# A change to a kernel

A Trainium2 kernel in Tile. Each change is traced through the code before it is run; then its result is given, and at the end why.

## The inputs

The reference program's inputs, by name, type and shape:

~~~text
x: float32 [8, 100, 1024]
ctx_2048: float32 [8, 722, 1024]
L0_attn_Wq: float32 [1024, 1024]
L0_attn_Wk: float32 [1024, 1024]
L0_attn_Wv: float32 [1024, 2048]
L0_attn_Wg: float32 [1024, 2048]
L0_attn_Wo: float32 [2048, 1024]
L0_attn_g_norm_weight: float32 [256]
L0_xattn_wq: float32 [1024, 2048]
L0_xattn_wk: float32 [1024, 512]
L0_xattn_wv: float32 [1024, 512]
L0_xattn_wo: float32 [2048, 1024]
L0_xattn_wk_ctx: float32 [1024, 512]
L0_xattn_wv_ctx: float32 [1024, 512]
L0_xattn_q_norm_w: float32 [128]
L0_xattn_k_norm_w: float32 [128]
L0_ffn_w_gate: float32 [4096, 1024]
L0_ffn_w_up: float32 [4096, 1024]
L0_ffn_w_down: float32 [1024, 4096]
~~~

## The kernel

This version passes the check below.

~~~python
import math
import concourse.bass as bass
import concourse.tile as tile
from concourse import bass_isa, mybir
from concourse.masks import make_identity
from concourse._compat import with_exitstack
F32 = mybir.dt.float32
FR = mybir.dt.float32r
AF = mybir.ActivationFunctionType
ALU = mybir.AluOpType
PSUM = bass.MemoryType.PSUM
DRAM = bass.MemoryType.DRAM
RED = bass_isa.ReduceOp
P = 128
B, T, D = 8, 100, 1024
NB = 4
N = NB * T
KT = D // P
QT = KT // 2
SC, SH = 722, 362
SN = [SH, SC - SH]
NC = 7
ORDER = (6, 5, 0, 1, 2, 3, 4)
C5 = SC - 5 * P
R6 = SC + T - 6 * P
NH1 = 8
NKV = 4
NHID = 32
GRP = 8
CUT = 5 * T
NEG = -1.0e30
LN_EXP = "natural_log_exp_and_others"
@with_exitstack
def decoder_layer(ctx, tc, xT, cT, w1, wo1, w2, wo2, wc, w3, wd, gw, qw, kw, trig, dec, mask, out):
    nc = tc.nc
    def sbuf(name, bufs, side=None):
        return tc.tile_pool(name=name, bufs=bufs, side=side, reuse_waits="tile")
    cp = ctx.enter_context(sbuf("const", 1))
    wp = ctx.enter_context(sbuf("wp", 1))
    dr = ctx.enter_context(tc.tile_pool(name="dr", bufs=1, space=DRAM))
    ps = ctx.enter_context(tc.tile_pool(name="ps", bufs=1, space=PSUM))
    banks = {"a": 3, "s": 4, "v": 1}
    def bank(tag):
        return ps.tile([P, 512], F32, tag=tag, name=tag, bufs=banks[tag])
    def f32(ap):
        return ap.bitcast(F32)
    def bt(ap):
        return ap.rearrange("p (b t) -> p b t", b=NB)
    def split(dst, src):
        split2(dst[:, 0], dst[:, 1], src)
    def split2(hi, lo, src):
        nc.scalar.copy(hi, src)
        nc.vector.tensor_tensor(lo, src, f32(hi), ALU.subtract)
    def load_w(src):
        st = wp.tile([P, KT * P], F32, tag="wst", name="wst", bufs=3)
        nc.sync.dma_start(out=st, in_=src)
        w = wp.tile([P, 2, KT * P], FR, tag="w", name="w", bufs=4)
        split(w, st)
        return w
    def load_ws(i):
        w = wp.tile([P, 2, KT * P], FR, tag="w", name="w", bufs=4)
        nc.sync.dma_start(out=f32(w), in_=f32(wcd[i]))
        return w
    def mm3(acc, lh, ll, rh, rl, start, stop):
        nc.tensor.matmul(acc, lh, rh, start=start, stop=False)
        nc.tensor.matmul(acc, lh, rl, start=False, stop=False)
        nc.tensor.matmul(acc, ll, rh, start=False, stop=stop)
    def pairs(ps):
        return ps[:, :4 * T].rearrange("p (b l t) -> p b l t", b=2, l=2)
    def mm_sum(acc, lh, ll, r):
        nc.tensor.matmul(acc, lh, r, start=True, stop=False)
        nc.tensor.matmul(acc[:, 0], ll, r[:, 0], start=False, stop=True)
    def fold(pool, dst, acc):
        n = acc.shape[0]
        t = pool.tile([P, 2, T], F32, tag="fold", name="fold")[0:n]
        nc.scalar.copy(t, acc[:, :, 1])
        nc.vector.tensor_tensor(dst, acc[:, :, 0], t, ALU.add)
    def mmw(acc, w, k, rh, rl, start, stop):
        c = slice(k * P, (k + 1) * P)
        mm3(acc, w[:, 0, c], w[:, 1, c], rh, rl, start, stop)
    turn = [0]
    def acc_tag():
        turn[0] += 1
        return "aaasss"[turn[0] % 6]
    def proj(w, z, n=N, tag="a"):
        acc = bank(tag)[:, :n]
        for k in range(KT):
            t = z[k // QT]
            mmw(acc, w, k, t[:, 0, k % QT, :n], t[:, 1, k % QT, :n], k == 0, k == KT - 1)
        return acc
    def ln_exp():
        tc.keep_in_program_order(nc.scalar.preload_act_table_set(LN_EXP))
    def inv_root(pool, ss, eps, n=N):
        r = pool.tile([P, n], F32, tag="r0", name="r0")
        nc.scalar.activation(r, ss, AF.Ln, bias=eps)
        nc.scalar.activation(r, r, AF.Exp, scale=-0.5)
        q = pool.tile([P, n], F32, tag="r1", name="r1")
        nc.scalar.activation(q, r, AF.Square)
        nc.vector.scalar_tensor_tensor(q, ss, eps, q, ALU.add, ALU.mult)
        nc.vector.scalar_tensor_tensor(q, q, 3.0, r, ALU.subtract, ALU.mult)
        return q
    def all_red(pool, x, tag, op=RED.add):
        y = pool.tile([P, N], F32, tag=tag, name=tag)
        nc.gpsimd.partition_all_reduce(y, x, P, op)
        return y
    def rope(pool, acc, cosw, sinw):
        t1 = pool.tile([P, N], F32, tag="t1", name="t1")
        t2 = pool.tile([P, N], F32, tag="t2", name="t2")
        a = bt(acc)
        h = P // 2
        nc.vector.tensor_tensor(bt(t1), a, cosw[:, None, :].to_broadcast([P, NB, T]), ALU.mult)
        nc.vector.tensor_tensor(bt(t2[0:h]), a[h:P], sinw[h:P, None, :].to_broadcast([h, NB, T]), ALU.mult)
        nc.vector.tensor_tensor(bt(t2[h:P]), a[0:h], sinw[0:h, None, :].to_broadcast([h, NB, T]), ALU.mult)
        nc.vector.tensor_tensor(t1, t1, t2, ALU.add)
        return t1
    def tokens_first(pool, acc):
        vt = pool.tile([P, N], F32, tag="vt", name="vt", bufs=1)
        nc.scalar.copy(vt, acc)
        tr = bank("s")
        for b in range(NB):
            nc.tensor.transpose(tr[0:T, b * P:(b + 1) * P], vt[:, b * T:(b + 1) * T], ident)
        return tr[0:T]
    o1d = dr.tile([NH1, P, 2, 2, 2, N], FR, name="o1d")
    qd = dr.tile([NKV, 4, P, B, 2, T], FR, name="qd")
    kd = dr.tile([NKV, P, B, 2, T], FR, name="kd")
    vd = dr.tile([NKV, T, B, 2, P], FR, name="vd")
    o2d = dr.tile([B, P, NKV, 4, 2, T], FR, name="o2d")
    zd = dr.tile([2, P, KT, N], F32, name="zd")
    zd2 = dr.tile([2, P, KT, N], F32, name="zd2")
    wcd = dr.tile([2 * NKV, P, 2, KT * P], FR, name="wcd")
    bigpool = sbuf("big", 2 * KT // QT)
    bp = bigpool.__enter__()
    def big(shape):
        return bp.tile(shape, FR, tag="big", name="big")
    ident = cp.tile([P, P], F32, name="ident")
    make_identity(nc, ident)
    onem = cp.tile([P, P], F32, name="onem")
    nc.vector.memset(onem, 1.0 / D)
    def const(v, name):
        t = cp.tile([P, 1], F32, name=name)
        nc.vector.memset(t, v)
        return t
    eps_ln = const(1e-5, "eps_ln")
    eps_o = const(256e-5, "eps_o")
    eps_k = const(128e-6, "eps_k")
    rks = []
    for i in range(2):
        rk = cp.tile([P, 6], F32, name=f"rk{i}")
        nc.vector.memset(rk, 1.0)
        rks.append(rk)
    msk = cp.tile([P, 2, T], F32, name="msk")
    wts = cp.tile([P, 4], F32, name="wts")
    gws = cp.tile([P, 2], F32, name="gws")
    kws = cp.tile([P, 1], F32, name="kws")
    tq = cp.tile([P, 2, T], F32, name="tq")
    tk = cp.tile([P, 2, T], F32, name="tk")
    def load_constants(p):
        trg = p.tile([P, 4, T], F32, name="trg", bufs=1)
        dcy = p.tile([T, NH1, T], F32, name="dcy", bufs=1)
        nc.sync.dma_start(out=trg, in_=trig)
        nc.sync.dma_start(out=dcy, in_=dec)
        nc.sync.dma_start(out=msk, in_=mask)
        nc.sync.dma_start(out=wts[:, 0:2], in_=gw)
        nc.sync.dma_start(out=wts[:, 2:3], in_=qw)
        nc.sync.dma_start(out=wts[:, 3:4], in_=kw)
        nc.vector.tensor_scalar(gws, wts[:, 0:2], -8.0, None, ALU.mult)
        nc.vector.tensor_scalar(kws, wts[:, 3:4], -0.5 * math.sqrt(P), None, ALU.mult)
        nc.vector.tensor_scalar(tq, trg[:, 2:4], wts[:, 2:3], None, ALU.mult)
        nc.vector.tensor_scalar(tk, trg[:, 2:4], wts[:, 3:4], None, ALU.mult)
        return trg, dcy
    def out_proj(half, w, load_o, res, yp, ybufs, p, zp, dst):
        og = load_o(half)
        y = yp.tile([P, KT, N], F32, tag="y", name="y", bufs=ybufs)
        s1 = p.tile([P, N], F32, tag="s1", name="s1", bufs=2)
        first = 4 if half == 0 else 1
        for ms in [range(first)] + [[m] for m in range(first, KT)]:
            accs = [bank(("aaasaaaa", "sssaaass")[half][m])[:, :N] for m in ms]
            for c in range(2):
                for m, acc in zip(ms, accs):
                    wt = load_w(w[m, c])
                    for k in range(KT):
                        kt = c * KT + k
                        rh, rl = og(kt)
                        a = acc if len(rh.shape) == 2 else bt(acc)
                        mmw(a, wt, k, rh, rl, kt == 0, kt == 2 * KT - 1)
            for m, acc in zip(ms, accs):
                rs = yp.tile([P, N], F32, tag="rs", name="rs", bufs=2)
                nc.sync.dma_start(out=rs, in_=res[half, :, m])
                nc.vector.tensor_tensor(y[:, m], acc, rs, ALU.add)
                add_up(s1, y, m)
        z = [zp.tile([P, 2, QT, N], FR, tag="z", name="z") for _ in range(2)]
        norm(y, s1, p, lambda m: dst[half, :, m], z, idle_pe=half == 1)
        return z
    def add_up(s1, y, m):
        if m > 0:
            nc.vector.tensor_tensor(s1, y[:, 0] if m == 1 else s1, y[:, m], ALU.add)
    def norm(y, s1, p, dst, z=None, idle_pe=False):
        n = y.shape[2]
        mean = bank("s")[:, :n]
        nc.tensor.matmul(mean, onem, s1, start=True, stop=True)
        var = bank("v")[:, :n]
        s2 = None
        for m in range(KT):
            nc.vector.tensor_tensor(y[:, m], y[:, m], mean, ALU.subtract)
            sq = p.tile([P, n], F32, tag="sq", name="sq", bufs=2)
            nc.scalar.activation(sq, y[:, m], AF.Square)
            if idle_pe:
                nc.tensor.matmul(var, onem, sq, start=m == 0, stop=m == KT - 1)
            elif m == 0:
                s2 = sq
            else:
                s3 = p.tile([P, n], F32, tag="s2", name="s2", bufs=2)
                nc.vector.tensor_tensor(s3, s2, sq, ALU.add)
                s2 = s3
        if not idle_pe:
            nc.tensor.matmul(var, onem, s2, start=True, stop=True)
        vs = p.tile([P, n], F32, tag="vs", name="vs")
        nc.scalar.copy(vs, var)
        r = inv_root(p, vs, eps_ln, n)
        for m in range(KT):
            nc.vector.scalar_tensor_tensor(y[:, m], y[:, m], -0.5, r, ALU.mult, ALU.mult)
            if z is not None:
                split(z[m // QT][:, :, m % QT], y[:, m])
            nc.sync.dma_start(out=dst(m), in_=y[:, m])
    with sbuf("l1", 2) as p:
        x = []
        for half in range(2):
            z = [big([P, 2, QT, N]) for _ in range(2)]
            if half == 0:
                w0 = load_w(w1[0, 0])
            for k in range(0, KT, 2):
                xs = p.tile([P, 2, N], F32, tag="xs", name="xs", bufs=4)
                nc.sync.dma_start(out=xs, in_=xT[half, :, k:k + 2])
                for i in range(2):
                    split(z[k // QT][:, :, k % QT + i], xs[:, i])
            if half == 0:
                trg, dcy = load_constants(p)
            x.append(z)
        for h in range(NH1):
            qk = [[None, None], [None, None]]
            for i in range(2):
                w = w0 if h == 0 and i == 0 else load_w(w1[h, i])
                for half in range(2):
                    t = rope(p, proj(w, x[half]), trg[:, 2 * i], trg[:, 2 * i + 1])
                    d = p.tile([P, NB, 2, T], FR, tag=f"qk{i}", name="qk")
                    split2(d[:, :, 0], d[:, :, 1], bt(t))
                    qk[i][half] = d
            v = [[None, None], [None, None]]
            for blk in range(2):
                w = load_w(w1[h, 2 + blk])
                for half in range(2):
                    tr = tokens_first(p, proj(w, x[half]))
                    vv = p.tile([T, 2, NB * P], FR, tag=f"v{blk}", name="vv")
                    split(vv, tr)
                    v[half][blk] = vv
            oo, sq = [[None, None], [None, None]], [[None, None], [None, None]]
            for half in range(2):
                q, k = qk[0][half], qk[1][half]
                pf = p.tile([T, NB, T], F32, tag="pf", name="pf")
                for b in range(0, NB, 2):
                    s = pairs(bank("v")[0:T])
                    for i in range(2):
                        mm_sum(s[:, i], k[:, b + i, 0], k[:, b + i, 1], q[:, b + i])
                    fold(p, pf[:, b:b + 2], s)
                nc.vector.tensor_tensor(pf, pf, dcy[:, h, None, :].to_broadcast([T, NB, T]), ALU.mult)
                pp = p.tile([T, NB, 2, T], FR, tag="pp", name="pp")
                split2(pp[:, :, 0], pp[:, :, 1], pf)
                for blk in range(2):
                    vv = v[half][blk]
                    ot = p.tile([P, N], F32, tag=f"ot{blk}", name="ot")
                    for b in range(0, NB, 2):
                        o = pairs(bank("s"))
                        for i in range(2):
                            e = slice((b + i) * P, (b + i + 1) * P)
                            mm_sum(o[:, i], vv[:, 0, e], vv[:, 1, e], pp[:, b + i])
                        fold(p, bt(ot)[:, b:b + 2], o)
                    s_ = p.tile([P, N], F32, tag=f"sq{blk}", name="sq")
                    nc.scalar.activation(s_, ot, AF.Square)
                    oo[half][blk] = ot
                    sq[half][blk] = s_
                nc.vector.tensor_tensor(sq[half][0], sq[half][0], sq[half][1], ALU.add)
            w = load_w(wc[h])
            nc.sync.dma_start(out=f32(wcd[h]), in_=f32(w))
            wg = [load_w(w1[h, 4 + blk]) for blk in range(2)]
            g = [[None, None], [None, None]]
            for half in range(2):
                for blk in range(2):
                    gs = p.tile([P, N], F32, tag=f"g{blk}", name="gs")
                    nc.scalar.activation(gs, proj(wg[blk], x[half]), AF.Silu)
                    g[half][blk] = gs
            ln_exp()
            for half in range(2):
                r = inv_root(p, all_red(p, sq[half][0], "ss"), eps_o)
                for blk in range(2):
                    t = oo[half][blk]
                    nc.vector.scalar_tensor_tensor(t, t, gws[:, blk:blk + 1], r, ALU.mult, ALU.mult)
                    nc.vector.tensor_tensor(t, t, g[half][blk], ALU.mult)
                    of = p.tile([P, 2, N], FR, tag="of", name="of")
                    split(of, t)
                    nc.sync.dma_start(out=f32(o1d[h, :, half, blk]), in_=f32(of))
    def load_o1(half):
        t = [big([P, 2, 2, 2, N]) for _ in range(4)]
        for h in range(NH1):
            nc.sync.dma_start(out=f32(t[h // 2][:, h % 2]), in_=f32(o1d[h, :, half]))
        return lambda k: (t[k // 4][:, k // 2 % 2, k % 2, 0], t[k // 4][:, k // 2 % 2, k % 2, 1])
    z1pool = sbuf("z1", 4)
    z1p = z1pool.__enter__()
    with sbuf("ln1", 1) as p:
        z1 = [out_proj(half, wo1, load_o1, xT, p, 2, p, z1p, zd) for half in range(2)]
    kapool = sbuf("ka", 2, "right")
    ka = kapool.__enter__()
    with sbuf("l2", 2) as p:
        for kv in range(NKV):
            for i0, i1 in ((0, 4), (4, 6)) if kv == 0 else ((0, 2), (2, 4), (4, 6)):
                ws = [load_w(w2[kv, i]) for i in range(i0, i1)]
                for half in range(2):
                    bs = slice(half * NB, (half + 1) * NB)
                    for i in range(i0, i1):
                        acc = proj(ws[i - i0], z1[half], tag=acc_tag())
                        if i == 5:
                            tr = tokens_first(p, acc).rearrange("p (b d) -> p b d", b=NB)
                            vs = p.tile([T, NB, 2, P], FR, tag="vs", name="vs", bufs=1)
                            split2(vs[:, :, 0], vs[:, :, 1], tr)
                            nc.sync.dma_start(out=f32(vd[kv, :, bs]), in_=f32(vs))
                            continue
                        sq = p.tile([P, N], F32, tag="sq", name="sq")
                        nc.scalar.activation(sq, acc, AF.Square)
                        ss = all_red(p, sq, "ss")
                        tb = tq if i < 4 else tk
                        t = rope(p, acc, tb[:, 0], tb[:, 1])
                        r = inv_root(p, ss, eps_k)
                        nc.vector.scalar_tensor_tensor(
                            t, t, -0.5 if i < 4 else -0.5 * math.sqrt(P), r, ALU.mult, ALU.mult)
                        d = p.tile([P, NB, 2, T], FR, tag="d", name="d", bufs=3)
                        split2(d[:, :, 0], d[:, :, 1], bt(t))
                        nc.sync.dma_start(out=f32(qd[kv, i, :, bs] if i < 4 else kd[kv, :, bs]), in_=f32(d))
    z1pool.__exit__(None, None, None)
    y2pool = sbuf("y2", 1)
    y2p = y2pool.__enter__()
    with sbuf("cx", 2) as p, sbuf("c1", 1) as p1:
        for b in range(B):
            cz = []
            for hf in range(2):
                n = SN[hf]
                z = [big([P, 2, QT, SH]) for _ in range(2)]
                for k in range(0, KT, 2):
                    cs = wp.tile([P, KT * P], F32, tag="wst", name="cs", bufs=3)
                    cs = cs[:, :2 * n].rearrange("p (k n) -> p k n", k=2)
                    nc.sync.dma_start(out=cs, in_=cT[b, :, k:k + 2, hf * SH:hf * SH + n])
                    split(z[k // QT][:, :, k % QT:k % QT + 2, :n], cs)
                cz.append(z)
            for kv in range(NKV):
                kall = ka.tile([P, 2, SC + T], FR, tag="kall", name="kall")
                nc.sync.dma_start(out=f32(kall[:, :, SC:]), in_=f32(kd[kv, :, b]))
                vall = p.tile([P, NC, 2, P], FR, tag="vall", name="vall")
                nc.sync.dma_start(out=f32(vall[C5:P, 5]), in_=f32(vd[kv, 0:P - C5, b]))
                nc.sync.dma_start(out=f32(vall[0:R6, 6]), in_=f32(vd[kv, P - C5:T, b]))
                q = p.tile([P, 4, 2, T], FR, tag="q", name="q")
                nc.sync.dma_start(out=f32(q).rearrange("p h l t -> p h (l t)"),
                                  in_=f32(qd[kv, :, :, b]).rearrange("h p l t -> p h (l t)"))
                wk, wv = load_ws(2 * kv), load_ws(2 * kv + 1)
                sq = ka.tile([P, SC], F32, tag="ksq", name="ksq", bufs=1)
                ss = ka.tile([P, 6 * P], F32, tag="kss", name="kss", bufs=1)
                nc.gpsimd.memset(ss[:, SC:], 1.0)
                for hf in range(2):
                    n, at = SN[hf], slice(hf * SH, hf * SH + SN[hf])
                    acc = proj(wk, cz[hf], n)
                    nc.scalar.activation(sq[:, at], acc, AF.Square)
                    nc.gpsimd.partition_all_reduce(ss[:, at], sq[:, at], P, RED.add)
                    nc.scalar.activation(kall[:, 0, at], acc, AF.Copy, scale=kws)
                    nc.vector.scalar_tensor_tensor(kall[:, 1, at], acc, kws, f32(kall[:, 0, at]), ALU.mult, ALU.subtract)
                vt = p.tile([P, SC], F32, bufs=1, tag="cvt", name="cvt")
                for hf in range(2):
                    nc.scalar.copy(vt[:, hf * SH:hf * SH + SN[hf]], proj(wv, cz[hf], SN[hf]))
                for c0, c1, rows in ((0, 3, P), (3, 5, P), (5, 6, C5)):
                    tr = bank("s")
                    for c in range(c0, c1):
                        nc.tensor.transpose(tr[0:rows, (c - c0) * P:(c - c0 + 1) * P], vt[:, c * P:c * P + rows], ident)
                    src = tr[0:rows, 0:(c1 - c0) * P].rearrange("p (c d) -> p c d", d=P)
                    split2(vall[0:rows, c0:c1, 0], vall[0:rows, c0:c1, 1], src)
                row = dr.tile([6, P], F32, tag="row", name="row", bufs=2)
                nc.sync.dma_start(out=row.rearrange("c p -> (c p)")[None, :], in_=ss[0:1])
                rr = p.tile([P, 6], F32, tag="rr", name="rr")
                with nc.allow_non_contiguous_dma("a row turned into a column"):
                    nc.sync.dma_start(out=rr, in_=row.rearrange("c p -> p c"))
                r0 = p.tile([P, 6], F32, tag="rr0", name="rr0")
                nc.scalar.activation(r0, rr, AF.Ln, bias=eps_k)
                nc.scalar.activation(r0, r0, AF.Exp, scale=-0.5)
                r1 = p.tile([P, 6], F32, tag="rr1", name="rr1")
                nc.vector.tensor_tensor(r1, r0, r0, ALU.mult)
                nc.vector.scalar_tensor_tensor(r1, rr, eps_k, r1, ALU.add, ALU.mult)
                rk = rks[kv % 2]
                nc.vector.scalar_tensor_tensor(rk[:, 0:5], r1[:, 0:5], 3.0, r0[:, 0:5], ALU.subtract, ALU.mult)
                nc.vector.scalar_tensor_tensor(rk[0:C5, 5:6], r1[0:C5, 5:6], 3.0, r0[0:C5, 5:6], ALU.subtract, ALU.mult)
                s = p1.tile([P, NC, N], F32, tag="s", name="s")
                mx = p.tile([P, N], F32, tag="mx", name="mx")
                for j, c in enumerate(ORDER):
                    rows = R6 if c == 6 else P
                    sp = bank("s")[0:rows, :N]
                    kh, kl = (kall[:, i, c * P:c * P + rows] for i in range(2))
                    mm3(sp.rearrange("p (h t) -> p h t", h=4), kh, kl, q[:, :, 0], q[:, :, 1], True, True)
                    sc = s[0:rows, j]
                    if c >= 5:
                        nc.vector.scalar_tensor_tensor(
                            bt(sc), bt(sp), rk[:, 5:6] if c == 5 else 1.0,
                            msk[0:rows, c - 5, None, :].to_broadcast([rows, 4, T]), ALU.mult, ALU.add)
                    else:
                        nc.scalar.activation(sc, sp, AF.Copy, scale=rk[:, c:c + 1])
                        nc.vector.tensor_tensor(mx, s[:, 1] if j == 2 else mx, sc, ALU.max)
                    if j == 2:
                        nc.vector.tensor_tensor(mx[0:R6], mx[0:R6], s[0:R6, 0], ALU.max)
                mb = all_red(p, mx, "mb", RED.max)
                ph = p1.tile([P, NC, N], FR, tag="ph", name="ph")
                pl = p1.tile([P, NC, N], FR, tag="pl", name="pl")
                sm = p.tile([P, N], F32, tag="mx", name="sm")
                for j0, j1, rows in ((0, 1, R6), (1, 3, P), (3, 5, P), (5, 7, P)):
                    e = s[0:rows, j0:j1]
                    nc.vector.tensor_tensor(e, e, mb[0:rows, None, :].to_broadcast([rows, j1 - j0, N]), ALU.subtract)
                    nc.scalar.activation(e, e, AF.Exp)
                    split2(ph[0:rows, j0:j1], pl[0:rows, j0:j1], e)
                    for j in range(max(j0, 2), j1):
                        nc.vector.tensor_tensor(sm, s[:, 1] if j == 2 else sm, s[:, j], ALU.add)
                    if j0 == 1:
                        nc.vector.tensor_tensor(sm[0:R6], sm[0:R6], s[0:R6, 0], ALU.add)
                sb = all_red(p, sm, "mb")
                ov = bank("v")[:, :N]
                for j, c in enumerate(ORDER):
                    rows = R6 if c == 6 else P
                    mm3(ov, vall[0:rows, c, 0], vall[0:rows, c, 1], ph[0:rows, j], pl[0:rows, j], j == 0, j == NC - 1)
                r = p.tile([P, N], F32, bufs=1, tag="r0", name="r0")
                nc.scalar.activation(r, sb, AF.Ln)
                nc.scalar.activation(r, r, AF.Exp, scale=-1.0)
                nc.vector.tensor_tensor(sb, sb, r, ALU.mult)
                nc.vector.scalar_tensor_tensor(r, sb, 2.0, r, ALU.subtract, ALU.mult)
                of = p.tile([P, N], F32, bufs=1, tag="ofs", name="ofs")
                nc.vector.scalar_tensor_tensor(of, ov, -1.0, r, ALU.mult, ALU.mult)
                oh = p.tile([P, 4, 2, T], FR, bufs=1, tag="oh", name="oh")
                split2(oh[:, :, 0], oh[:, :, 1], bt(of))
                nc.sync.dma_start(out=f32(o2d[b, :, kv]), in_=f32(oh))
    def load_o2(half):
        t = [big([P, NB, 4, 2, T]) for _ in range(NKV)]
        for g in range(NKV):
            nc.sync.dma_start(
                out=f32(t[g]).rearrange("p b h l t -> p b (h l t)"),
                in_=f32(o2d[half * NB:(half + 1) * NB, :, g]).rearrange("b p h l t -> p b (h l t)"))
        return lambda k: (t[k // 4][:, :, k % 4, 0], t[k // 4][:, :, k % 4, 1])
    kapool.__exit__(None, None, None)
    z2p = ctx.enter_context(sbuf("z2", 4, "right"))
    with sbuf("lnp2", 1) as p:
        z2 = [out_proj(half, wo2, load_o2, zd, y2p, 1, p, z2p, zd2) for half in range(2)]
    y2pool.__exit__(None, None, None)
    bigpool.__exit__(None, None, None)
    with sbuf("ff", 2) as p, sbuf("ln3", 1) as lnp:
        y2 = p.tile([P, KT, 2 * N], F32, name="y2", bufs=1)
        for gr in range(NHID // GRP):
            hid = []
            step = 2 if gr == 0 else 1
            for i0 in range(0, GRP, step):
                ws = [(load_w(w3[gr * GRP + i, 0]), load_w(w3[gr * GRP + i, 1])) for i in range(i0, i0 + step)]
                hid += [p.tile([P, 2, 2 * N], FR, tag="hd", name="hd", bufs=GRP + 1) for _ in ws]
                for half in range(2):
                    at = slice(half * N, (half + 1) * N)
                    for hd, (wg, wu) in zip(hid[-step:], ws):
                        ag, au = (proj(w, z2[half], tag=acc_tag()) for w in (wg, wu))
                        gs = p.tile([P, N], F32, tag="gs", name="gs")
                        nc.scalar.activation(gs, ag, AF.Silu)
                        nc.vector.tensor_tensor(gs, gs, au, ALU.mult)
                        split(hd[:, :, at], gs)
            last = gr == NHID // GRP - 1
            if last:
                ln_exp()
            parts = [(0, N), (N, 2 * N)]
            for part in ([[(0, CUT)], [(CUT, 2 * N)]] if last else [parts]):
                s1 = lnp.tile([P, part[0][1] - part[0][0]], F32, tag="s1", name="s1", bufs=2) if last else None
                for m in range(KT):
                    w = load_w(wd[gr, m])
                    for a, e in part:
                        acc = bank(acc_tag())[:, :e - a]
                        for k in range(GRP):
                            mmw(acc, w, k, hid[k][:, 0, a:e], hid[k][:, 1, a:e], k == 0, k == GRP - 1)
                        y = y2[:, m, a:e]
                        rs = y
                        if gr == 0:
                            rs = p.tile([P, N], F32, tag="rs", name="rs")
                            nc.sync.dma_start(out=rs, in_=zd2[a // N, :, m])
                        nc.vector.tensor_tensor(y, rs, acc, ALU.add)
                        if last:
                            add_up(s1, y2[:, :, a:e], m)
                if last:
                    norm(y2[:, :, a:e], s1, lnp, lambda m: out[:, m, a:e], idle_pe=a > 0)
def _chunks(w, n):
    import numpy as np
    K, M = w.shape
    a = w.reshape(K // (n * P), n, P, M // P, P)
    return np.ascontiguousarray(a.transpose(3, 0, 2, 1, 4)).reshape(M // P, K // (n * P), P, n * P)
def _constants():
    import numpy as np
    inv = 1.0 / 10000.0 ** (np.arange(0, P, 2, dtype=np.float32) / np.float32(P))
    fr = np.arange(T, dtype=np.float32)[:, None] * inv.astype(np.float32)[None, :]
    cos, sin = np.cos(fr).T, np.sin(fr).T
    c = np.concatenate([cos, cos], 0)
    s = np.concatenate([sin, -sin], 0)
    sc = np.float32(P ** -0.5)
    trig = np.stack([c * sc, s * sc, c, s], 1).astype(np.float32)
    gamma = 1.0 - np.exp2(-5.0 - np.arange(NH1, dtype=np.float64))
    i = np.arange(T)
    diff = i[None, :] - i[:, None]
    d = np.where(diff[None] >= 0, np.exp2(np.log2(gamma)[:, None, None] * np.maximum(diff, 0)[None]), 0.0)
    dec = np.ascontiguousarray(d.transpose(1, 0, 2)).astype(np.float32)
    own = np.where(diff < 0, np.float32(NEG), np.float32(0.0)).astype(np.float32)
    mask = np.zeros((P, 2, T), np.float32)
    mask[C5:, 0] = own[:P - C5]
    mask[:R6, 1] = own[P - C5:]
    return trig, dec, mask
def kernel(**inputs):
    import numpy as np
    import concourse.bacc as bacc
    from concourse.bass_utils import run_bass_kernel_spmd as run
    a = {k: np.asarray(v) for k, v in inputs.items()}
    xT = a["x"].reshape(2, N, KT, P).transpose(0, 3, 2, 1)
    cT = a["ctx_2048"].reshape(B, SC, KT, P).transpose(0, 3, 2, 1)
    q, k, v, g = (_chunks(a["L0_attn_W" + c], KT)[:, 0] for c in "qkvg")
    w1 = np.concatenate([q[:, None], k[:, None], v.reshape(NH1, 2, P, -1), g.reshape(NH1, 2, P, -1)], 1)
    wo1 = _chunks(a["L0_attn_Wo"], KT)
    q, k, v = (_chunks(a["L0_xattn_w" + c], KT)[:, 0] for c in "qkv")
    w2 = np.concatenate([q.reshape(NKV, 4, P, -1), k[:, None], v[:, None]], 1)
    wo2 = _chunks(a["L0_xattn_wo"], KT)
    k, v = (_chunks(a["L0_xattn_w%s_ctx" % c], KT)[:, 0] for c in "kv")
    wc = np.stack([k, v], 1).reshape(2 * NKV, P, -1)
    g, u = (_chunks(a["L0_ffn_w_" + c].T, KT)[:, 0] for c in ("gate", "up"))
    w3 = np.stack([g, u], 1)
    wd = _chunks(a["L0_ffn_w_down"].T, GRP).transpose(1, 0, 2, 3)
    gw = a["L0_attn_g_norm_weight"].reshape(2, P).T
    qw = a["L0_xattn_q_norm_w"].reshape(P, 1)
    kw = a["L0_xattn_k_norm_w"].reshape(P, 1)
    trig, dec, mask = _constants()
    ins = dict(xT=xT, cT=cT, w1=w1, wo1=wo1, w2=w2, wo2=wo2, wc=wc, w3=w3, wd=wd, gw=gw, qw=qw, kw=kw,
               trig=trig, dec=dec, mask=mask)
    nc = bacc.Bacc("TRN2", target_bir_lowering=False, num_devices=1)
    arrays, args = {}, []
    for name, arr in ins.items():
        arr = np.ascontiguousarray(arr)
        arrays["in_" + name] = arr
        args.append(nc.dram_tensor("in_" + name, arr.shape, mybir.dt.from_np(arr.dtype), kind="ExternalInput").ap())
    args.append(nc.dram_tensor("out_y", (P, KT, 2 * N), F32, kind="ExternalOutput").ap())
    with tile.TileContext(nc, schedule_with_timeline_sim=True) as tc:
        decoder_layer(tc, *args)
    r = run(nc, [arrays], core_ids=[0])
    y = np.asarray(r.results[0]["out_y"])
    return np.ascontiguousarray(y.reshape(P, KT, B, T).transpose(2, 3, 1, 0)).reshape(B, T, D)
~~~

## The check

Each version is built for the chip and then run in the instruction-level simulator with its race detector on. The run must end, and the outputs must be finite and agree with the reference within bounds. A version can fail by a data race, a semaphore race, a deadlock, NaN or inf, wrong values, a read of memory that it has not written, or a refusal by the build. The simulator fills memory that was never written with NaN and refuses most reads of bytes that still belong to an earlier tile. Tile gives a tile its slot at its first write; tiles of one tag take their slots in the order in which the code first writes them, while other ready work may be reordered; a deadlock over slots is found when the kernel is built. The race detector takes semaphore waits and drains, with what follows from them, as order. Queue order serves between TensorE's matmuls and transposes, except in the row-tile case below; on another engine it does not order a compute instruction's write after an earlier compute instruction's read, whatever the distance. It also counts as data races, when nothing orders them, two engines on one PSUM bank and 32-partition quadrant, reads included; two matmuls from different row tiles of one tiling mode into one bank and quadrant; and two Pool instructions in which different Q7 cores both read or both write the same 16 partitions, the cores being counted from each operand's start partition. A wait on an engine's compute instruction covers its earlier compute instructions. Most reads of SBUF or PSUM bytes last written under another tensor's name are refused, padding included.

## Change 1, to the kernel above

~~~diff
--- before.py
+++ after.py
@@ -26,7 +26,7 @@
 NH1 = 8
 NKV = 4
 NHID = 32
-GRP = 8
+GRP = 4
 CUT = 5 * T
 NEG = -1.0e30
 LN_EXP = "natural_log_exp_and_others"
@@ -168,7 +168,7 @@
         nc.vector.tensor_scalar(tq, trg[:, 2:4], wts[:, 2:3], None, ALU.mult)
         nc.vector.tensor_scalar(tk, trg[:, 2:4], wts[:, 3:4], None, ALU.mult)
         return trg, dcy
-    def out_proj(half, w, load_o, res, yp, ybufs, p, zp, dst):
+    def out_proj(half, w, load_o, res, yp, ybufs, p, make_z, dst, after=None):
         og = load_o(half)
         y = yp.tile([P, KT, N], F32, tag="y", name="y", bufs=ybufs)
         s1 = p.tile([P, N], F32, tag="s1", name="s1", bufs=2)
@@ -188,8 +188,10 @@
                 nc.sync.dma_start(out=rs, in_=res[half, :, m])
                 nc.vector.tensor_tensor(y[:, m], acc, rs, ALU.add)
                 add_up(s1, y, m)
-        z = [zp.tile([P, 2, QT, N], FR, tag="z", name="z") for _ in range(2)]
+        z = make_z(half)
         norm(y, s1, p, lambda m: dst[half, :, m], z, idle_pe=half == 1)
+        if after is not None:
+            after(half, y)
         return z
     def add_up(s1, y, m):
         if m > 0:
@@ -306,7 +308,8 @@
     z1pool = sbuf("z1", 4)
     z1p = z1pool.__enter__()
     with sbuf("ln1", 1) as p:
-        z1 = [out_proj(half, wo1, load_o1, xT, p, 2, p, z1p, zd) for half in range(2)]
+        z1 = [out_proj(half, wo1, load_o1, xT, p, 2, p, lambda _: [z1p.tile([P, 2, QT, N], FR, tag="z", name="z")
+                                                                 for _ in range(2)], zd) for half in range(2)]
     kapool = sbuf("ka", 2, "right")
     ka = kapool.__enter__()
     with sbuf("l2", 2) as p:
@@ -445,49 +448,161 @@
                 in_=f32(o2d[half * NB:(half + 1) * NB, :, g]).rearrange("b p h l t -> p b (h l t)"))
         return lambda k: (t[k // 4][:, :, k % 4, 0], t[k // 4][:, :, k % 4, 1])
     kapool.__exit__(None, None, None)
-    z2p = ctx.enter_context(sbuf("z2", 4, "right"))
+    fp = ctx.enter_context(sbuf("fp", 1, "right"))
+    z2pool = sbuf("z2", 1, "right")
+    z2p = z2pool.__enter__()
+    zb = {}
+    def z_tile(name):
+        return z2p.tile([P, 2, QT, N], FR, tag=name, name=name)
+    def temp(bufs=8):
+        return fp.tile([P, N], F32, tag="s", name="s", bufs=bufs)
+    zz = fp.tile([P, 2, 2, QT, N], FR, tag="y2", name="zz")
+    def make_z2(half):
+        if half == 0:
+            return [z_tile("b11"), zz[:, 0]]
+        return [zz[:, 1], z_tile("b22")]
+    def mix(dst, pairs):
+        for j, (a, b, op) in enumerate(pairs):
+            t = temp()
+            nc.vector.tensor_tensor(t, a, b, op)
+            split(dst[:, :, j], t)
+    def after2(half, y):
+        if half == 0:
+            zb["b21-b11"] = z_tile("b21-b11")
+            mix(zb["b21-b11"], [(y[:, QT + j], y[:, j], ALU.subtract) for j in range(QT)])
+            return
+        y1 = [y2p.tile([P, N], F32, tag="rs", name="rs", bufs=2) for _ in range(KT)]
+        for m in range(KT):
+            nc.sync.dma_start(out=y1[m], in_=zd2[0, :, m])
+        js = range(QT)
+        for name, pairs in (("b11+b22", [(y1[j], y[:, QT + j], ALU.add) for j in js]),
+                            ("b12-b22", [(y[:, j], y[:, QT + j], ALU.subtract) for j in js]),
+                            ("b21+b22", [(y1[QT + j], y[:, QT + j], ALU.add) for j in js]),
+                            ("b11+b12", [(y1[j], y[:, j], ALU.add) for j in js])):
+            zb[name] = big([P, 2, QT, N])
+            mix(zb[name], pairs)
     with sbuf("lnp2", 1) as p:
-        z2 = [out_proj(half, wo2, load_o2, zd, y2p, 1, p, z2p, zd2) for half in range(2)]
+        z2 = [out_proj(half, wo2, load_o2, zd, y2p, 1, p, make_z2, zd2, after2) for half in range(2)]
+    zb["b11"], zb["b22"] = z2[0][0], z2[1][1]
     y2pool.__exit__(None, None, None)
+    ring = [0]
+    def next_bank():
+        ring[0] += 1
+        return bank("aaassssv"[ring[0] % 8])[:, :N]
+    H = QT * P
+    def load_raw(src):
+        st = wp.tile([P, KT * P], F32, tag="wst", name="wst", bufs=3)
+        nc.sync.dma_start(out=st, in_=src)
+        return st
+    def product(acc, w, c, z, start):
+        for k in range(QT):
+            e = slice(c * H + k * P, c * H + (k + 1) * P)
+            mm3(acc, w[:, 0, e], w[:, 1, e], zb[z][:, 0, k], zb[z][:, 1, k], start and k == 0, k == QT - 1)
+    def seven(p, i, part):
+        r0, r1 = load_raw(w3[i, part]), load_raw(w3[i + 1, part])
+        a11, a12, a21, a22 = r0[:, :H], r0[:, H:], r1[:, :H], r1[:, H:]
+        def w_pair(*ops):
+            w = wp.tile([P, 2, KT * P], FR, tag="w", name="w", bufs=4)
+            for c, (x, y, op, keep) in enumerate(ops):
+                t = x
+                if y is not None:
+                    t = x if not keep else p.tile([P, H], F32, tag="as", name="as")
+                    nc.vector.tensor_tensor(t, x, y, op)
+                e = slice(c * H, (c + 1) * H)
+                split2(w[:, 0, e], w[:, 1, e], t)
+            return w
+        t0 = w_pair((a21, a22, ALU.add, True), (a22, None, None, True))
+        t1 = w_pair((a11, a22, ALU.add, True), (a11, None, None, True))
+        t2 = w_pair((a12, a22, ALU.subtract, True), (a21, a11, ALU.subtract, False))
+        t3 = w_pair((a11, a12, ALU.add, False))
+        m2 = next_bank()
+        product(m2, t0, 0, "b11", True)
+        s2 = temp()
+        nc.scalar.copy(s2, m2)
+        m4 = next_bank()
+        product(m4, t0, 1, "b21-b11", True)
+        s4 = temp()
+        nc.scalar.copy(s4, m4)
+        m17 = next_bank()
+        product(m17, t1, 0, "b11+b22", True)
+        s1 = temp()
+        nc.scalar.copy(s1, m17)
+        nc.vector.tensor_tensor(s1, s1, s2, ALU.subtract)
+        nc.vector.tensor_tensor(s2, s2, s4, ALU.add)
+        m36 = next_bank()
+        product(m36, t1, 1, "b12-b22", True)
+        s3 = temp()
+        nc.scalar.copy(s3, m36)
+        product(m17, t2, 0, "b21+b22", False)
+        nc.vector.tensor_tensor(s4, s4, m17, ALU.add)
+        product(m36, t2, 1, "b11+b12", False)
+        nc.vector.tensor_tensor(s1, s1, m36, ALU.add)
+        m5 = next_bank()
+        product(m5, t3, 0, "b22", True)
+        nc.vector.tensor_tensor(s4, s4, m5, ALU.subtract)
+        nc.vector.tensor_tensor(s3, s3, m5, ALU.add)
+        return s4, s3, s2, s1
+    with sbuf("ff", 1) as p:
+        def new_hid():
+            return [p.tile([P, 2, 2 * N], FR, tag="hd", name="hd", bufs=GRP) for _ in range(2)]
+        def gate(i):
+            g = seven(p, i, 0)
+            for t in g:
+                nc.scalar.activation(t, t, AF.Silu)
+            return g
+        def hidden(i, g):
+            u = seven(p, i, 1)
+            hid = new_hid()
+            for n, (a, b) in enumerate(zip(g, u)):
+                nc.vector.tensor_tensor(a, a, b, ALU.mult)
+                split(hid[n // 2][:, :, n % 2 * N:(n % 2 + 1) * N], a)
+            return hid
+        def down(gr, hid, a, e, s1=None):
+            for m in range(0, KT, 2):
+                w = load_w(wd[gr, m // 2])
+                for i in range(2):
+                    for a0 in range(a, e, CUT if s1 is not None else N):
+                        e0 = min(e, a0 + (CUT if s1 is not None else N))
+                        acc = bank(acc_tag())[:, :e0 - a0]
+                        for k in range(GRP):
+                            mmw(acc, w, i * GRP + k, hid[k][:, 0, a0:e0], hid[k][:, 1, a0:e0], k == 0, k == GRP - 1)
+                        y = y2[:, m + i, a0:e0]
+                        nc.vector.tensor_tensor(y, y, acc, ALU.add)
+                    if s1 is not None:
+                        add_up(s1, y2[:, :, a:e], m + i)
+        ws = [[load_w(w3[i, part]) for part in range(2)] for i in range(2)]
+        hid = None
+        for half in range(2):
+            gs = []
+            for i in range(2):
+                ag, au = (proj(w, z2[half], tag=acc_tag()) for w in ws[i])
+                t = temp()
+                nc.scalar.activation(t, ag, AF.Silu)
+                nc.vector.tensor_tensor(t, t, au, ALU.mult)
+                gs.append(t)
+            hid = hid or new_hid()
+            for i in range(2):
+                split(hid[i][:, :, half * N:(half + 1) * N], gs[i])
+        y2 = fp.tile([P, KT, 2 * N], F32, tag="y2", name="y2")
+        for half in range(2):
+            nc.sync.dma_start(out=y2[:, :, half * N:(half + 1) * N], in_=zd2[half])
+        g = gate(2)
+        hid += hidden(2, g)
+        for gr in range(NHID // GRP - 1):
+            i = (gr + 1) * GRP
+            g = gate(i)
+            down(gr, hid, 0, 2 * N)
+            hid = hidden(i, g)
+            g = gate(i + 2)
+            hid += hidden(i + 2, g)
+        z2pool.__exit__(None, None, None)
+        ln_exp()
+        with sbuf("ln3", 1, "right") as lnp:
+            for a, e in ((0, CUT), (CUT, 2 * N)):
+                s1 = lnp.tile([P, e - a], F32, tag="s1", name="s1", bufs=2)
+                down(NHID // GRP - 1, hid, a, e, s1)
+                norm(y2[:, :, a:e], s1, lnp, lambda m: out[:, m, a:e], idle_pe=a > 0)
     bigpool.__exit__(None, None, None)
-    with sbuf("ff", 2) as p, sbuf("ln3", 1) as lnp:
-        y2 = p.tile([P, KT, 2 * N], F32, name="y2", bufs=1)
-        for gr in range(NHID // GRP):
-            hid = []
-            step = 2 if gr == 0 else 1
-            for i0 in range(0, GRP, step):
-                ws = [(load_w(w3[gr * GRP + i, 0]), load_w(w3[gr * GRP + i, 1])) for i in range(i0, i0 + step)]
-                hid += [p.tile([P, 2, 2 * N], FR, tag="hd", name="hd", bufs=GRP + 1) for _ in ws]
-                for half in range(2):
-                    at = slice(half * N, (half + 1) * N)
-                    for hd, (wg, wu) in zip(hid[-step:], ws):
-                        ag, au = (proj(w, z2[half], tag=acc_tag()) for w in (wg, wu))
-                        gs = p.tile([P, N], F32, tag="gs", name="gs")
-                        nc.scalar.activation(gs, ag, AF.Silu)
-                        nc.vector.tensor_tensor(gs, gs, au, ALU.mult)
-                        split(hd[:, :, at], gs)
-            last = gr == NHID // GRP - 1
-            if last:
-                ln_exp()
-            parts = [(0, N), (N, 2 * N)]
-            for part in ([[(0, CUT)], [(CUT, 2 * N)]] if last else [parts]):
-                s1 = lnp.tile([P, part[0][1] - part[0][0]], F32, tag="s1", name="s1", bufs=2) if last else None
-                for m in range(KT):
-                    w = load_w(wd[gr, m])
-                    for a, e in part:
-                        acc = bank(acc_tag())[:, :e - a]
-                        for k in range(GRP):
-                            mmw(acc, w, k, hid[k][:, 0, a:e], hid[k][:, 1, a:e], k == 0, k == GRP - 1)
-                        y = y2[:, m, a:e]
-                        rs = y
-                        if gr == 0:
-                            rs = p.tile([P, N], F32, tag="rs", name="rs")
-                            nc.sync.dma_start(out=rs, in_=zd2[a // N, :, m])
-                        nc.vector.tensor_tensor(y, rs, acc, ALU.add)
-                        if last:
-                            add_up(s1, y2[:, :, a:e], m)
-                if last:
-                    norm(y2[:, :, a:e], s1, lnp, lambda m: out[:, m, a:e], idle_pe=a > 0)
 def _chunks(w, n):
     import numpy as np
     K, M = w.shape
@@ -530,6 +645,7 @@
     g, u = (_chunks(a["L0_ffn_w_" + c].T, KT)[:, 0] for c in ("gate", "up"))
     w3 = np.stack([g, u], 1)
     wd = _chunks(a["L0_ffn_w_down"].T, GRP).transpose(1, 0, 2, 3)
+    wd = wd.reshape(NHID // GRP, KT // 2, 2, P, GRP * P).transpose(0, 1, 3, 2, 4).reshape(-1, KT // 2, P, KT * P)
     gw = a["L0_attn_g_norm_weight"].reshape(2, P).T
     qw = a["L0_xattn_q_norm_w"].reshape(P, 1)
     kw = a["L0_xattn_k_norm_w"].reshape(P, 1)
~~~

### Trace

Step 1, the diff in order.
- GRP 8 to 4: hid groups of four chunks, NHID // GRP = 8 groups.
- `out_proj` takes `make_z` and a callback `after`, called after `norm`. The layer 1 call passes a lambda with the old z tiles.
- A new right-side pool `fp`, and the right-side pool `z2` now with bufs=1. Tags: `s` (8 slots), `y2` (1 slot, shared by `zz` and later `y2`), `b11`, `b22`, `b21-b11`.
- `after2` forms operand sums. It uses `fp` tag `s`, `y2p` tag `rs` (bufs=2), and four `big` tiles.
- `seven` replaces pairs of `proj`, over PSUM ring `aaassssv`, `w`, `wst`, `as` and `s`.
- New feed-forward loop; `bigpool` exits later, `z2pool` before `ln3` opens; `ln3` moves to the right.
- Host: `wd` is reshaped to two m chunks per row.

Step 2, host layout. `_chunks(down.T, 4)` gives (8, 8, 128, 512); after its transpose the first axis is gr. The reshape gives (8, 4, 2, 128, 512), then (8, 4, 128, 1024). `load_w(wd[gr, m // 2])` takes [128, 1024], and `mmw(acc, w, i * GRP + k, ...)` picks columns (4i+k)*128, which is m+i, chunk k. Indices agree for m=0, i=0 and for m=6, i=1, k=3 (column block 7).

Step 3, algebra of `seven`. With M1=(a11+a22)(b11+b22), M2=(a21+a22)b11, M3=a11(b12-b22), M4=a22(b21-b11), M5=(a11+a12)b22, M6=(a21-a11)(b11+b12), M7=(a12-a22)(b21+b22): s4 = M4+(M1+M7)-M5 = C11; s3 = M3+M5 = C12; s2 = M2+M4 = C21; s1 = M1-M2+(M3+M6) = C22. The return order s4, s3, s2, s1 matches `hid[n // 2]` and `n % 2`. In-place writes: a21 is overwritten only in t2, after t0 read it. a11 is overwritten in t3, after t1 and t2 read it. Values hold.

Step 4, does reading m17 and then adding to it break accumulation? M1 opens with start=True. ScalarE copies; `product(m17, t2, 0, "b21+b22", False)` adds with start=False. The Trainium skill's PSUM page says that a matmul without `first_mm` adds where the written bit is set, that `last_mm` has no effect, and that a synchronised read of a partial sum is allowed. m36 takes its own bank, so no clear reaches m17. Tile orders the bank's accesses by its dependencies. By that page, nothing fails there on the chip.

Step 5, space in the `lnp2` phase, bytes per partition. const 3680; wp 3*4096+4*8192 = 45056; big 4*12800 = 51200; y2 12800+2*1600 = 16000; lnp2 (s1, sq, s2 two each, vs, r0, r1) 14400; fp 8*1600+25600 = 38400; z2 3*12800 = 38400. Total 207136 against about 212,800. It fits by about 5,700. In the ff phase y2 and lnp2 are gone and hd 25600 plus `as` 2048 come: 204384. That fits too. Pool nesting on each side is last in, first out.

Step 6, `zz` and `y2` on one slot. `zz` is last read by `proj(w, z2[half])` for chunks 0 and 1; `zb` keeps only `z2[0][0]` and `z2[1][1]`. The `y2` load from `zd2` follows in code and can wait for those reads without a cycle.

Step 7, `after2(0, y)`. Four temps are made in turn, each dead after its split; `y` then frees its one slot for half 1. No wait points backwards.

Step 8, `after2(1, y)`. The lines are:
`y1 = [y2p.tile([P, N], F32, tag="rs", name="rs", bufs=2) for _ in range(KT)]`
`nc.sync.dma_start(out=y1[m], in_=zd2[0, :, m])`
KT is 8, so eight tiles compete for two slots. Does each earlier tile die before its slot is wanted? The out_proj `rs` tiles free normally, so y1[0] and y1[1] get the slots. y1[2] needs y1[0] or y1[1] released.
Reads of y1[0]: the first mix, `(y1[j], y[:, QT + j], ALU.add)` with j=0, and the fourth mix, "b11+b12", `(y1[j], y[:, j], ALU.add)` with j=0. y1[1] likewise is read in the fourth mix. Thus neither releases before the fourth mix.

Step 9, can the fourth mix run before y1[2] arrives? Its add reads y1[0] and y[:, 0], both present, so data alone would permit it. Its destination is `t = temp()`, tag `s`. Counting in `after2(1)`: temps 1-4 belong to b11+b22, 5-8 to b12-b22, 9-12 to b21+b22, and 13-16 to b11+b12. The fourth mix's j=0 writes temp 13. Tiles of one tag are first written in code order, so temp 13 follows temp 3. Temp 3 is `y1[2] + y[:, 6]`, which needs the load of y1[2]. That load waits for y1[0] or y1[1] to release, which waits for temp 13 or 14. The cycle is: load y1[2] → release y1[0] → temp 13 → temp 3 → load y1[2].
Could eight temp slots help? No: the count of free slots is not the obstacle, the order of first writes is. The b12-b22 mix does not touch y1 but its temps 5-8 also come after 3. The `big` tag repeats the order, with b11+b12 last of four.

Step 10, remaining places. `hd` has four slots: `hidden(i, g)` writes after `down` has read the old four, so it closes. Temp use there peaks at 4 (g) + 4 (u) = 8, equal to the slots. `w` holds t0..t3 in four slots, all written before the products and freed by them. `wst` has r0, r1 and one spare. `down` at the end takes widths 500 and 300, within a 512-column bank. No GpSimd access to PSUM is added, and each new VectorE add has at most one PSUM input.

Step 11, weighing. The arithmetic and space hold. The y1 slot cycle of steps 8 and 9 lies on every schedule allowed by the order of first writes, and it is met when slots are assigned at build time, ahead of any simulated value or race. The forecast is a deadlock over the `rs` slots.

Verdict before the run: it deadlocks (chance of passing: 4 in 100).

### Result

The version deadlocked.

~~~text
DeadlockException: Deadlock detected!
Tile y2_18401 (needed by I-18402, InstDMACopy from kernel.py::588) is waiting for a slot of tag 'y2' (without tag= or offset=, a tile's tag is its name) of pool 'fp' (bufs=1); all of that tag's slots are held by zz_16862.
Tile rs_18072 (needed by I-18080, InstDMACopy from kernel.py::476) is waiting for a slot of tag 'rs' (without tag= or offset=, a tile's tag is its name) of pool 'y2' (bufs=2); all of that tag's slots are held by rs_18070, rs_18071.
Tile wst_18543 (needed by I-18544, InstDMACopy from kernel.py::495) is waiting for a slot of tag 'wst' (without tag= or offset=, a tile's tag is its name) of pool 'wp' (bufs=3); all of that tag's slots are held by wst_18404, wst_18406, wst_18541.
Tile a_18344 (needed by I-18345, InstMatmult from kernel.py::65) is waiting for a slot of tag 'a' (without tag= or offset=, a tile's tag is its name) of pool 'ps' (bufs=3); all of that tag's slots are held by a_18179, a_18204, a_18316.
If the tiles on a line above must be live at the same time, raise bufs= for their tag or give some of them another tag.
  line 662, in kernel: with tile.TileContext(nc, schedule_with_timeline_sim=True) as tc:
~~~

## Why change 1 failed

Another version passed the same check. Against the failing version (the hunks that bear on the fault; 2 others are left out):

~~~diff
--- before.py
+++ after.py
@@ -463,7 +463,11 @@
         return [zz[:, 1], z_tile("b22")]
     def mix(dst, pairs):
         for j, (a, b, op) in enumerate(pairs):
-            t = temp()
+            if not isinstance(a, bass.AP):
+                rs = y2p.tile([P, N], F32, tag="rs", name="rs", bufs=2)
+                nc.sync.dma_start(out=rs, in_=zd2[0, :, a])
+                a = rs
+            t = y2p.tile([P, N], F32, tag="mix", name="mix")
             nc.vector.tensor_tensor(t, a, b, op)
             split(dst[:, :, j], t)
     def after2(half, y):
@@ -471,14 +475,11 @@
             zb["b21-b11"] = z_tile("b21-b11")
             mix(zb["b21-b11"], [(y[:, QT + j], y[:, j], ALU.subtract) for j in range(QT)])
             return
-        y1 = [y2p.tile([P, N], F32, tag="rs", name="rs", bufs=2) for _ in range(KT)]
-        for m in range(KT):
-            nc.sync.dma_start(out=y1[m], in_=zd2[0, :, m])
         js = range(QT)
-        for name, pairs in (("b11+b22", [(y1[j], y[:, QT + j], ALU.add) for j in js]),
+        for name, pairs in (("b11+b22", [(j, y[:, QT + j], ALU.add) for j in js]),
                             ("b12-b22", [(y[:, j], y[:, QT + j], ALU.subtract) for j in js]),
-                            ("b21+b22", [(y1[QT + j], y[:, QT + j], ALU.add) for j in js]),
-                            ("b11+b12", [(y1[j], y[:, j], ALU.add) for j in js])):
+                            ("b21+b22", [(QT + j, y[:, QT + j], ALU.add) for j in js]),
+                            ("b11+b12", [(j, y[:, j], ALU.add) for j in js])):
             zb[name] = big([P, 2, QT, N])
             mix(zb[name], pairs)
     with sbuf("lnp2", 1) as p:
~~~

`y1 = [... tag="rs", name="rs", bufs=2) for _ in range(KT)]` asks for eight tiles in two slots and loads all eight ahead of any use. `y1[0]` and `y1[1]` take the slots; the message shows `rs_18072` waiting on `rs_18070` and `rs_18071`, very likely `y1[2]` behind `y1[0]` and `y1[1]`. Each holder is read in the first mix and again in the fourth, "b11+b12".

A fourth-mix add writes a `temp()` of tag `s`: temp 13 for `y1[0]`, 14 for `y1[1]`, counting within `after2(1, y)`. Tiles of one tag are first written in code order, so both follow temp 3, `y1[2]` plus `y[:, 6]`, whose load needs the slot. The cycle closes. The stated slot rule, with the code's order, decides it; the message confirms the `rs` wait. The `y2`, `wst` and `a` lines are likely work stuck behind it.

The repair drops the eight preloads and passes an index. `mix` loads a fresh `rs` from `zd2[0, :, a]` beside its single add, twelve loads in all, so every slot is released by the add that follows. That removes the cycle, not merely the report. The separate `mix` tag is not what breaks it.

On a chip. The build stops while the instructions are being ordered, so no program exists and nothing reaches a chip.

The trace in hindsight. The forecast was right, and by the real cause. Steps 8 and 9 decided it: two slots for eight tiles, holders read again in the fourth mix, and temp 13 after temp 3. Recounted, the sixteen temps, the 207136 and 204384 byte sums, the `wd` indices and the seven products hold. The result settles only the `rs` doubt. Step 4, matmuls resumed on a bank after a ScalarE copy, was not run, and the hunks shown do not tell whether the passing version keeps that pattern. Step 6's `zz` to `y2` reuse appears in the message as a wait, and the shown diff leaves it unchanged. The trace named no second fault.

To carry over. When a change preloads more tiles than its tag has slots, find the last read of the first holders and check whether that read must follow, by the first-write order of any other tag, work that needs a tile still waiting.
